# A change to a kernel

A Trainium2 kernel in Tile for eight cores. Each change is traced through the code before it is run; then its result is given, and at the end why.

## The inputs

From the reference program:

~~~python
kernel_name = 'mk_xattn_ffn_d1_seqx_r4_d6382c'
~~~

The reference program's inputs, by name, type and shape, before any split over the cores:

~~~text
x: bfloat16 [64, 128, 256]
ctx_1024: bfloat16 [64, 128, 256]
L0_xattn_Wq: bfloat16 [256, 16]
L0_xattn_bq: bfloat16 [16]
L0_xattn_Wout: bfloat16 [256, 256]
L0_xattn_bout: bfloat16 [256]
L0_ffn_w_gate: bfloat16 [704, 256]
L0_ffn_w_up: bfloat16 [704, 256]
L0_ffn_w_down: bfloat16 [256, 704]
~~~

## The kernel

This version passes the check below.

~~~python
import math
from contextlib import ExitStack
import ml_dtypes
import numpy as np
import concourse.bass as bass
import concourse.tile as tile
from concourse import mybir
from concourse.libnrt import PhysicalAddress, get_dma_mask_from_physical, logical_to_physical_core_id
BF = mybir.dt.bfloat16
F16 = mybir.dt.float16
F32 = mybir.dt.float32
U16 = mybir.dt.uint16
ALU = mybir.AluOpType
ACTF = mybir.ActivationFunctionType
AX = mybir.AxisListType
SHARD = ("core_a", "core_b", "hbm")
GROUPS = [list(range(8))]
K_TOP = int(2 * np.log(512))
NEG = -3.0e38
CQ = 16384.0 / 6.0
MAGIC = 1.5 * 2.0**32
def input_shard_spec():
    return {
        "x": (SHARD, None, None),
        "ctx_1024": (SHARD, None, None),
        "L0_ffn_w_down": (SHARD, None),
    }
def _tables():
    n = 128
    m = np.arange(n)
    freq = np.concatenate([np.arange(65), np.arange(1, 64)])
    is_sin = np.arange(n) >= 65
    ang = 2 * np.pi * np.outer(freq, m) / n
    cosm, sinm = np.cos(ang), np.sin(ang)
    H = np.where(is_sin[:, None], sinm, cosm)
    S = np.zeros((n, n))
    for f in range(1, 64):
        S[f, 64 + f] = 1
        S[64 + f, f] = 1
    g = np.where((freq == 0) | (freq == 64), 1.0, 2.0)[:, None] / n
    sgn = np.where(is_sin, 1.0, -1.0)[:, None]
    noedge = ((freq != 0) & (freq != 64))[:, None]
    M1 = g * cosm / 1024.0
    M2 = sgn * g * sinm / 1024.0 * noedge
    C1 = cosm
    C2 = -sgn * sinm * noedge
    Minv = g * H
    bf = np.concatenate([S.T, Minv.T, np.eye(n)], axis=1).astype(ml_dtypes.bfloat16)
    f32 = np.concatenate([M1, M2, C1, C2], axis=1).astype(np.float32)
    sel = np.zeros((128, 8, 128))
    for b in range(8):
        for k in range(128):
            sel[64 + b * 8 + k % 8, b, k] = 1
    sel = sel.astype(ml_dtypes.bfloat16)
    selt = np.ascontiguousarray(sel[64:].transpose(2, 1, 0))
    sel = sel.reshape(128, 1024)
    return np.ascontiguousarray(H.T).astype(ml_dtypes.bfloat16), bf, f32, sel, selt
def kernel(tc, ins, outs):
    nc = tc.nc
    out = outs[0]
    x, ctx = ins["x"], ins["ctx_1024"]
    ht_np, bf_np, f32_np, sel_np, selt_np = _tables()
    ht_dram = nc.inline_tensor(ht_np, name="tab_ht")
    bf_dram = nc.inline_tensor(bf_np, name="tab_bf")
    f32_dram = nc.inline_tensor(f32_np, name="tab_f32")
    sel_dram = nc.inline_tensor(sel_np, name="tab_sel")
    selt_dram = nc.inline_tensor(selt_np, name="tab_selt")
    ET = mybir.EngineType
    with (
        tc.sbuf_pool(name="cst", bufs=1) as cst,
        tc.sbuf_pool(name="wk", bufs=2) as wk,
        tc.sbuf_pool(name="sm", bufs=2) as sm,
        tc.psum_pool(name="px", bufs=2) as px,
        tc.psum_pool(name="pt", bufs=2) as pt,
        ExitStack() as tail,
    ):
        xt = cst.tile([128, 8, 256], BF, name="xt")
        ct = cst.tile([128, 8, 256], BF, name="ct")
        HT = cst.tile([128, 128], BF, name="HT")
        tb = cst.tile([128, 384], BF, name="tb")
        tf = cst.tile([128, 512], F32, name="tf")
        wq = cst.tile([128, 2, 16], BF, name="wq")
        wo = cst.tile([128, 2, 256], BF, name="wo")
        bq = cst.tile([1, 16], BF, name="bq")
        bo = cst.tile([1, 256], BF, name="bo")
        wraw = cst.tile([128, 704], BF, name="wraw")
        sel = cst.tile([128, 1024], BF, name="sel")
        hqa = cst.tile([128, 8, 768], BF, name="hqa")
        xr = x.rearrange("b m d -> m b d")
        cr = ctx.rearrange("b m d -> m b d")
        nc.sync.dma_start(xt[:, 0:2, :], xr[:, 0:2, :])
        nc.sync.dma_start(xt[:, 2:5, :], xr[:, 2:5, :])
        nc.scalar.dma_start(HT[:], ht_dram[:])
        nc.sync.dma_start(xt[:, 5:8, :], xr[:, 5:8, :])
        nc.scalar.dma_start(ct[:, 0:4, :], cr[:, 0:4, :])
        nc.sync.dma_start(ct[:, 4:8, :], cr[:, 4:8, :])
        nc.sync.dma_start(wq[:], ins["L0_xattn_Wq"].rearrange("(c k) h -> k c h", c=2))
        nc.sync.dma_start(bq[:], ins["L0_xattn_bq"].rearrange("(o h) -> o h", o=1))
        nc.sync.dma_start(tb[:], bf_dram[:])
        pid = nc.sync.partition_id()
        for name, off in (("L0_ffn_w_gate", 0), ("L0_ffn_w_up", 256)):
            wv = ins[name].rearrange("(b j) k -> j b k", j=16)
            for jj in range(2):
                nc.sync.dma_start(
                    wraw[jj * 44 : (jj + 1) * 44, off : off + 256],
                    wv[bass.ds(pid * 2 + jj, 1), :, :].rearrange("j b k -> (j b) k"),
                )
        nc.sync.dma_start(wraw[96:128, :], ins["L0_ffn_w_down"][:, :])
        nc.sync.dma_start(tf[:], f32_dram[:])
        nc.sync.dma_start(wo[:], ins["L0_xattn_Wout"].rearrange("(p l) c -> l p c", p=2))
        nc.sync.dma_start(bo[:], ins["L0_xattn_bout"].rearrange("(o h) -> o h", o=1))
        nc.sync.dma_start(sel[:], sel_dram[:])
        nc.sync.dma_start(hqa[:, :, 704:768], selt_dram[:])
        ST, MINVT, ID = (tb[:, k * 128 : (k + 1) * 128] for k in range(3))
        M1, M2, C1, C2 = (tf[:, k * 128 : (k + 1) * 128] for k in range(4))
        stack = ExitStack()
        pa = stack.enter_context(tc.psum_pool(name="pa", bufs=4))
        stack.enter_context(tc.manual_schedule(engines={ET.PE, ET.Activation, ET.DVE, ET.Pool}))
        avg = cst.tile([128, 128], BF, name="avg")
        nc.vector.memset(avg[:], 1.0 / 256.0)
        hot = cst.tile([128, 512], BF, name="hot")
        nc.vector.memset(hot[:], 0.0)
        epsc = cst.tile([128, 1], F32, name="epsc")
        nc.vector.memset(epsc[:], 1e-5)
        warm = cst.tile([1, 4], F32, name="warm")
        nc.scalar.activation(out=warm[:, 0:1], in_=epsc[0:1, :], func=ACTF.Sqrt)
        ones = cst.tile([8, 128], F32, name="ones")
        nc.vector.memset(ones[:], 1.0)
        onesb = cst.tile([1, 128], BF, name="onesb")
        nc.vector.memset(onesb[:], 0.0)
        nc.vector.memset(onesb[:, 64:128], 1.0)
        e0 = cst.tile([1, 128], BF, name="e0")
        nc.vector.memset(e0[:], 0.0)
        nc.vector.memset(e0[:, 0:1], 128.0)
        nhalf = cst.tile([128, 2], F32, name="nhalf")
        nc.gpsimd.memset(nhalf[:], -0.5)
        wl = cst.tile([128, 16, 44], BF, name="wl")
        nc.gpsimd.memset(wl[:], 0.0)
        wqn = cst.tile([128, 768], BF, name="wqn")
        nc.gpsimd.memset(wqn[:, 704:768], 0.0)
        def warmup(ps, n):
            for _ in range(n):
                nc.tensor.matmul(ps, lhsT=avg[:], rhs=hot[:, 0 : ps.shape[1]], start=True, stop=True, skip_group_check=True)
        w0 = px.tile([128, 512], F32, tag="x1", name="w0")
        warmup(w0[:], 7)
        st = cst.tile([128, 8, 6], F32, name="st")
        mv = cst.tile([128, 8, 2], F32, name="mv")
        sd = cst.tile([128, 8], F32, name="sd")
        rs = cst.tile([128, 8], F32, name="rs")
        hts = cst.tile([128, 8, 128], BF, name="hts")
        wqc = cst.tile([128, 2, 16], BF, name="wqc")
        cf = cst.tile([128, 2, 8, 128], BF, name="cf")
        xf = cst.tile([128, 2, 8, 128], BF, name="xf")
        P = {}
        def bn1(b):
            nc.vector.bn_stats(out=st[:, b, :], in_=xt[:, b, :])
        def ag1(b):
            nc.vector.bn_aggr(out=mv[:, b, :], in_=st[:, b, :])
        def sqrt1(q):
            bs = slice(q * 4, q * 4 + 4)
            nc.scalar.activation(out=sd[:, bs], in_=mv[:, bs, 1], func=ACTF.Sqrt, bias=epsc[:], scale=1.0)
        def rec1(q):
            bs = slice(q * 4, q * 4 + 4)
            nc.vector.reciprocal(out=rs[:, bs], in_=sd[:, bs])
        def hts1(b):
            nc.vector.tensor_scalar(out=hts[:, b, :], in0=HT[:], scalar1=rs[:, b : b + 1], scalar2=None, op0=ALU.mult)
        def dft(key, src, q, rhs):
            ps = [pa.tile([128, 512], F32, tag="d", name="dps") for kc in range(2)]
            for i in range(4):
                for kc in range(2):
                    nc.tensor.matmul(
                        ps[kc][:, i * 128 : (i + 1) * 128],
                        lhsT=src[:, q * 4 + i, kc * 128 : (kc + 1) * 128],
                        rhs=rhs(q * 4 + i),
                        start=True,
                        stop=True,
                    )
            P[key, q] = ps
        def dev(key, dst, q, kc, eng):
            o = dst[:, kc, q * 4 : (q + 1) * 4, :].rearrange("p b r -> p (b r)")
            (nc.scalar.copy if eng is nc.scalar else nc.vector.tensor_copy)(out=o, in_=P[key, q][kc][:])
        def project(src, w, dst):
            nc.tensor.matmul(
                dst, lhsT=e0[:], rhs=bq[:, None, :].to_broadcast([1, 8, 16]),
                start=True, stop=False, skip_group_check=True,
            )
            for b in range(8):
                for kc in range(2):
                    nc.tensor.matmul(
                        dst[:, b * 16 : (b + 1) * 16], lhsT=src[:, kc, b, :], rhs=w[:, kc, :],
                        start=False, stop=(kc == 1 and b == 7), skip_group_check=True,
                    )
        bn1(0)
        bn1(1)
        ag1(0)
        bn1(2)
        ag1(1)
        bn1(3)
        ag1(2)
        ag1(3)
        dft("c", ct, 0, lambda b: HT[:])
        sqrt1(0)
        dev("c", cf, 0, 0, nc.scalar)
        dev("c", cf, 0, 1, nc.scalar)
        dft("c", ct, 1, lambda b: HT[:])
        mps = pt.tile([128, 512], F32, tag="pt", name="mps")
        for kc in range(2):
            nc.tensor.matmul(mps[:, 0:16], lhsT=avg[:], rhs=wq[:, kc, :], start=(kc == 0), stop=(kc == 1))
        warmup(w0[:], 2)
        bn1(4)
        bn1(5)
        ag1(4)
        bn1(6)
        ag1(5)
        bn1(7)
        ag1(6)
        ag1(7)
        sqrt1(1)
        dev("c", cf, 1, 0, nc.scalar)
        dev("c", cf, 1, 1, nc.scalar)
        rec1(0)
        for b in range(4):
            hts1(b)
        rec1(1)
        for b in range(4, 8):
            hts1(b)
        dft("x", xt, 0, lambda b: hts[:, b, :])
        nc.vector.tensor_tensor(
            out=wqc[:], in0=wq[:], in1=mps[:, None, 0:16].to_broadcast([128, 2, 16]), op=ALU.subtract
        )
        dft("x", xt, 1, lambda b: hts[:, b, :])
        bps = px.tile([128, 512], F32, tag="x1", name="bps")
        project(cf, wq, bps[:, 0:128])
        warmup(w0[:], 1)
        dev("x", xf, 0, 1, nc.vector)
        dev("x", xf, 0, 0, nc.scalar)
        bsb = cst.tile([128, 128], BF, name="bsb")
        nc.scalar.copy(out=bsb[:].rearrange("r (p b) -> r p b", p=2), in_=bps[:, 0:128].rearrange("r (b p) -> r p b", p=2))
        b2ps = pt.tile([128, 512], F32, tag="pt", name="b2ps")
        nc.tensor.matmul(b2ps[:, 0:128], lhsT=ST, rhs=bsb[:], start=True, stop=True)
        dev("x", xf, 1, 1, nc.vector)
        dev("x", xf, 1, 0, nc.scalar)
        b2sb = cst.tile([128, 128], BF, name="b2sb")
        nc.scalar.copy(out=b2sb[:], in_=b2ps[:, 0:128])
        warmup(w0[:], 1)
        aps = px.tile([128, 512], F32, tag="x1", name="aps")
        project(xf, wqc, aps[:, 0:128])
        for k in range(2):
            nc.gpsimd.tensor_copy(
                out=wl[0:88, :, k * 16 : (k + 1) * 16],
                in_=wraw[0:88, k * 256 : (k + 1) * 256].rearrange("p (b j) -> p j b", j=16),
            )
        nc.gpsimd.tensor_copy(out=wl[96:128, :, :], in_=wraw[96:128, :].rearrange("p (b j) -> p j b", j=16))
        wa = cst.tile([128, 44], BF, name="wa")
        ws = cst.tile([128, 44], BF, name="ws")
        wr = cst.tile([128, 44], BF, name="wr")
        wt = cst.tile([128, 704], F16, name="wt")
        wtv = wt[:].rearrange("p (j b) -> p j b", b=44)
        wqv = wqn[:, 0:704].rearrange("p (j b) -> p j b", b=44)
        nc.vector.tensor_reduce(
            out=wa[:], in_=wl[:].rearrange("p j b -> p b j"), axis=AX.X, op=ALU.max, apply_absolute_value=True
        )
        nc.vector.tensor_scalar(
            out=ws[:], in0=wa[:], scalar1=16384.0 / 6.0, scalar2=16384.0 * 1e-12, op0=ALU.mult, op1=ALU.max
        )
        T = cst.tile([128, 2], F32, name="T")
        junk = cst.tile([128, 2, 128], F32, name="junk")
        for k, bb in enumerate((bsb, b2sb)):
            nc.vector.tensor_tensor_reduce(
                out=junk[:, k, :].rearrange("r (p b) -> r p b", p=2),
                in0=aps[:, 0:128].rearrange("r (b p) -> r p b", p=2),
                in1=bb[:].rearrange("r (p b) -> r p b", p=2), scale=1.0, scalar=0.0,
                op0=ALU.mult, op1=ALU.add, accum_out=T[:, k : k + 1],
            )
        cps = pt.tile([128, 512], F32, tag="pt", name="cps")
        w1 = pa.tile([128, 512], F32, tag="d", name="w1")
        warmup(w1[:], 1)
        nc.tensor.matmul(cps[0:1, 0:128], lhsT=T[:, 0:1], rhs=M1, start=True, stop=False)
        nc.tensor.matmul(cps[0:1, 0:128], lhsT=T[:, 1:2], rhs=M2, start=False, stop=True)
        with nc.allow_low_precision(reason="bf16 block scale"):
            nc.vector.reciprocal(out=wr[:], in_=ws[:])
        crow = cst.tile([1, 128], F32, name="crow")
        nc.vector.tensor_copy(out=crow[:], in_=cps[0:1, 0:128])
        call = cst.tile([8, 128], F32, name="call")
        with tc.collective(replica_groups=GROUPS, shared_outs=[call[:]], sems=1) as cc:
            inc = cc.remote_dma_broadcast_einops(call[:], crow[:], remote_sem=cc.sems[0], repeat="R p c -> S (R p) c")
            cc.wait_inc(cc.sems[0], inc, acquire=[call[:]])
        nps = [pa.tile([128, 512], F32, tag="d", name="nps") for p in range(2)]
        nx = cst.tile([128, 2, 257], BF, name="nx")
        nsum = cst.tile([128, 2], F32, name="nsum")
        bx = cst.tile([1, 257], BF, name="bx")
        bsum = cst.tile([1, 1], F32, name="bsum")
        for p in range(2):
            nc.tensor.matmul(nps[p][:, 0:256], lhsT=MINVT, rhs=wo[:, p, :], start=True, stop=True)
        nc.scalar.activation(out=warm[:, 1:2], in_=epsc[0:1, :], func=ACTF.Exp)
        for p in range(2):
            nc.scalar.activation(
                out=nx[:, p, 0:256], in_=nps[p][:, 0:256], func=ACTF.Copy, accum_out=nsum[:, p : p + 1]
            )
        nc.scalar.activation(out=bx[:, 0:256], in_=bo[:], func=ACTF.Copy, accum_out=bsum[:])
        nc.gpsimd.tensor_scalar(out=nx[:, :, 256], in0=nsum[:], scalar1=-1.0 / 256.0, scalar2=None, op0=ALU.mult)
        nc.gpsimd.tensor_scalar(out=bx[:, 256:257], in0=bsum[:], scalar1=-1.0 / 256.0, scalar2=None, op0=ALU.mult)
        nc.vector.tensor_tensor(
            out=wtv, in0=wl[:], in1=wr[:, None, :].to_broadcast([128, 16, 44]), op=ALU.mult
        )
        wtu = wt[:].bitcast(U16)
        nc.vector.tensor_scalar(out=wtu, in0=wtu, scalar1=255.0, scalar2=None, op0=ALU.add)
        nc.vector.tensor_scalar(out=wtu, in0=wtu, scalar1=0xFE00, scalar2=None, op0=ALU.bitwise_and)
        nc.vector.tensor_tensor(
            out=wqv, in0=wtv, in1=ws[:, None, :].to_broadcast([128, 16, 44]), op=ALU.mult
        )
        wtmp = cst.tile([128, 4, 128], BF, name="wtmp")
        for k in range(2):
            nc.gpsimd.tensor_copy(
                out=wtmp[0:88, k * 2 : (k + 1) * 2, :].rearrange("p c q -> p (c q)").rearrange("p (j b) -> p j b", b=16),
                in_=wqv[0:88, :, k * 16 : (k + 1) * 16],
            )
        warmup(w1[:], 4)
        sps = pt.tile([128, 512], F32, tag="pt", name="sps")
        cs = sps[:, 0:128]
        nc.tensor.matmul(cs, lhsT=ones[:], rhs=call[:], start=True, stop=True)
        warmup(w1[:], 3)
        wtp = pa.tile([128, 1024], BF, tag="d", name="wtp")
        for k in range(4):
            nc.tensor.transpose(wtp[:, k * 88 : (k + 1) * 88], wtmp[0:88, k, :], ID[0:88, 0:88])
        for ic in range(6):
            nc.tensor.transpose(
                wtp[:, 352 + ic * 32 : 352 + (ic + 1) * 32],
                wqn[96:128, ic * 128 : (ic + 1) * 128],
                ID[96:128, 96:128],
            )
        m8 = cst.tile([128, 16], F32, name="m8")
        c2 = cst.tile([128, 128], F32, name="c2")
        c3 = cst.tile([128, 128], F32, name="c3")
        nmx = cst.tile([128, 1], F32, name="nmx")
        ex = cst.tile([128, 3, 128], F32, name="ex")
        es = cst.tile([128, 4], F32, name="es")
        jk = cst.tile([128, 3, 128], F32, name="jk")
        nc.vector.max(out=m8[:, 0:8], in_=cs)
        nc.vector.tensor_scalar(out=nmx[:], in0=m8[:, 0:1], scalar1=-1.0, scalar2=None, op0=ALU.mult)
        nc.vector.match_replace(out=c2[:], in_to_replace=m8[:, 0:8], in_values=cs, imm_value=NEG)
        nc.scalar.activation(out=ex[:, 0, :], in_=cs, func=ACTF.Exp, bias=nmx[:], scale=1.0)
        nc.scalar.activation(out=warm[:, 2:3], in_=epsc[0:1, :], func=ACTF.Silu)
        nc.vector.max(out=m8[:, 8:16], in_=c2[:])
        nc.vector.memset(m8[:, K_TOP:16], NEG)
        nc.gpsimd.tensor_tensor(out=ex[:, 1, :], in0=ex[:, 0, :], in1=C1, op=ALU.mult)
        nc.gpsimd.tensor_tensor(out=ex[:, 2, :], in0=ex[:, 0, :], in1=C2, op=ALU.mult)
        nc.vector.match_replace(out=c3[:], in_to_replace=m8[:, 8:16], in_values=c2[:], imm_value=NEG)
        def top(k):
            nc.vector.scalar_tensor_tensor(
                out=jk[:, k, :], in0=c3[:], scalar=-1.0e38, in1=ex[:, k, :], op0=ALU.is_le, op1=ALU.mult,
                accum_out=es[:, k : k + 1],
            )
        uu = cst.tile([128, 2, 2, 128], BF, name="uu")
        nc.gpsimd.memset(uu[:, :, :, 0:64], 0.0)
        def mix(k):
            nc.vector.tensor_scalar(
                out=uu[:, k, :, 64:128], in0=(bsb, b2sb)[k][:].rearrange("r (p b) -> r p b", p=2),
                scalar1=es[:, k + 1 : k + 2], scalar2=es[:, 3:4], op0=ALU.mult, op1=ALU.mult,
            )
        xc = cst.tile([128, 8, 256], BF, name="xc")
        def xc1(b):
            nc.vector.tensor_scalar(
                out=xc[:, b, :], in0=xt[:, b, :], scalar1=mv[:, b, 0:1], scalar2=None, op0=ALU.subtract
            )
        wsh = cst.tile([128, 544], BF, name="wsh")
        nc.scalar.copy(out=wsh[:], in_=wtp[:, 0:544])
        wall = cst.tile([128, 8, 544], BF, name="wall")
        with tc.collective(replica_groups=GROUPS, shared_outs=[wall[:]], sems=1, stream="w") as cc:
            inc = cc.remote_dma_broadcast_einops(wall[:], wsh[:], remote_sem=cc.sems[0], repeat="R p f -> S p R f")
            cc.wait_inc(cc.sems[0], inc, acquire=[wall[:]])
        top(0)
        top(1)
        nc.vector.reciprocal(out=es[:, 3:4], in_=es[:, 0:1])
        top(2)
        mix(0)
        mix(1)
        xc1(0)
        ap_ = pt.tile([128, 512], F32, tag="pt", name="ap_")
        warmup(w1[:], 5)
        mp_ = pa.tile([128, 512], F32, tag="d", name="mp_")
        def amm(dst, c0, c1, k):
            for p in range(2):
                nc.tensor.matmul(
                    dst, lhsT=uu[:, k, p, :], rhs=nx[:, p, c0:c1],
                    start=False, stop=(k == 1 and p == 1), skip_group_check=True,
                )
        nc.tensor.matmul(
            ap_[:, 0:256], lhsT=onesb[:], rhs=bx[:, 0:256], start=True, stop=False, skip_group_check=True
        )
        nc.tensor.matmul(
            mp_[:, 0:1], lhsT=onesb[:], rhs=bx[:, 256:257], start=True, stop=False, skip_group_check=True
        )
        amm(mp_[:, 0:1], 256, 257, 0)
        amm(ap_[:, 0:256], 0, 256, 0)
        amm(mp_[:, 0:1], 256, 257, 1)
        amm(ap_[:, 0:256], 0, 256, 1)
        na = cst.tile([128, 1], F32, name="na")
        nc.vector.tensor_copy(out=na[:], in_=mp_[:, 0:1])
        Ac = cst.tile([128, 256], BF, name="Ac")
        nc.scalar.activation(
            out=Ac[:], in_=ap_[:, 0:256], func=ACTF.Identity, bias=na[:], scale=1.0
        )
        xc1(1)
        xc1(2)
        A = cst.tile([128, 256], BF, name="A")
        nc.vector.tensor_copy(out=A[64:128, :], in_=ap_[64:128, 0:256])
        nc.gpsimd.tensor_copy(out=wall[64:128, :, 512:544], in_=A[64:128, :].rearrange("p (r c) -> p r c", r=8))
        stack.close()
        pgu = tail.enter_context(tc.psum_pool(name="pgu", bufs=2))
        UNITS = ((0,), (1, 2), (3, 4), (5, 6), (7,))
        NU = len(UNITS)
        osb = [cst.tile([128, 256], BF, name=f"osb{b}") for b in range(8)]
        recv = [cst.tile([128, 7, 256], BF, name=f"recv{b}") for b in range(8)]
        V = {}
        def on(fn):
            def run(t, *a):
                if 0 <= t < NU:
                    fn(t, len(UNITS[t]), *a)
            return run
        def identity(ps, src, t, n, stop):
            b0 = UNITS[t][0]
            nc.tensor.matmul(
                ps, lhsT=ID, rhs=src[:, b0 : b0 + n, :].rearrange("p b d -> p (b d)"),
                start=True, stop=stop, skip_group_check=True,
            )
        @on
        def x1mm(t, n):
            x1 = px.tile([128, 512], F32, tag="x1", name="x1")
            identity(x1[:, 0 : n * 256], xc, t, n, False)
            for k, b in enumerate(UNITS[t]):
                nc.tensor.matmul(
                    x1[:, k * 256 : (k + 1) * 256],
                    lhsT=sel[:, b * 128 : (b + 1) * 128],
                    rhs=Ac[:],
                    start=False, stop=(k == n - 1), skip_group_check=True,
                )
            V["x1", t] = x1
        @on
        def bn(t, n):
            ss = sm.tile([128, n], F32, tag="ss", name="ss")
            for k in range(n):
                sj = wk.tile([128, 256], BF, tag="sj", name="sj")
                nc.scalar.activation(
                    out=sj[:], in_=V["x1", t][:, k * 256 : (k + 1) * 256], func=ACTF.Square, accum_out=ss[:, k : k + 1]
                )
            V["ss", t] = ss
        @on
        def rstd(t, n):
            ve = sm.tile([128, n], F32, tag="ve", name="ve")
            nc.gpsimd.tensor_scalar(
                out=ve[:], in0=V["ss", t][:], scalar1=CQ**-2 / 256.0, scalar2=CQ**-2 * 1e-5, op0=ALU.mult, op1=ALU.add
            )
            rs2 = sm.tile([128, n], F32, tag="rs2", name="rs2")
            nc.gpsimd.tensor_tensor(out=rs2[:], in0=ve[:], in1=nhalf[:, 0:n], op=ALU.pow)
            V["rs", t] = rs2
        @on
        def xq(t, n):
            q = wk.tile([128, n, 256], BF, tag="xq", name="xq")
            for k in range(n):
                nc.scalar.copy(
                    out=q[:, k, :].rearrange("p (j b) -> p j b", b=16),
                    in_=V["x1", t][:, k * 256 : (k + 1) * 256].rearrange("p (b j) -> p j b", j=16),
                )
            V["x", t] = q
        def q_red(key, t, n, nb, k0, k1):
            if k0 == 0:
                V[key + "a", t] = sm.tile([128, n, nb], BF, tag=key + "a", name="av")
            nc.vector.tensor_reduce(
                out=V[key + "a", t][:, k0:k1, :],
                in_=V[key, t][:, k0:k1, :].rearrange("p t (j b) -> p t b j", b=nb),
                axis=AX.X, op=ALU.max, apply_absolute_value=True,
            )
        def q_s(key, t, n, nb):
            s = sm.tile([128, n, nb], BF, tag=key + "s", name="s")
            nc.vector.tensor_scalar(
                out=s[:], in0=V[key + "a", t][:], scalar1=16384.0 / 6.0, scalar2=16384.0 * 1e-12,
                op0=ALU.mult, op1=ALU.max,
            )
            V[key + "s", t] = s
        def q_r(key, t, n, nb):
            r = sm.tile([128, n, nb], BF, tag=key + "r", name="r")
            with nc.allow_low_precision(reason="bf16 block scale"):
                nc.vector.reciprocal(out=r[:], in_=V[key + "s", t][:])
            V[key + "r", t] = r
            V[key + "t", t] = wk.tile([128, n, 16 * nb], F16, tag=key + "t", name="tt")
        def q_t(key, t, k, nb, eng):
            eng.tensor_tensor(
                out=V[key + "t", t][:, k, :].rearrange("p (j b) -> p j b", b=nb),
                in0=V[key, t][:, k, :].rearrange("p (j b) -> p j b", b=nb),
                in1=V[key + "r", t][:, k, None, :].to_broadcast([128, 16, nb]),
                op=ALU.mult,
            )
        def q_m(key, t):
            tu = V[key + "t", t][:].bitcast(U16)
            nc.vector.tensor_scalar(out=tu, in0=tu, scalar1=MAGIC, scalar2=-MAGIC, op0=ALU.add, op1=ALU.add)
        def q_o(key, t, k, nb, dst, eng):
            eng.tensor_tensor(
                out=dst.rearrange("p (j b) -> p j b", b=nb),
                in0=V[key + "t", t][:, k, :].rearrange("p (j b) -> p j b", b=nb),
                in1=V[key + "s", t][:, k, None, :].to_broadcast([128, 16, nb]),
                op=ALU.mult,
            )
        xred = on(lambda t, n: q_red("x", t, n, 16, 0, n))
        @on
        def xs(t, n):
            s = sm.tile([128, n, 16], BF, tag="xs", name="s")
            for k in range(n):
                nc.vector.tensor_scalar(
                    out=s[:, k, :], in0=V["xa", t][:, k, :], scalar1=V["rs", t][:, k : k + 1],
                    scalar2=16384.0 * 1e-12, op0=ALU.mult, op1=ALU.max,
                )
            V["xs", t] = s
        @on
        def xr(t, n):
            r0 = sm.tile([128, n, 16], F32, tag="xr0", name="r0")
            nc.vector.reciprocal(out=r0[:], in_=V["xs", t][:])
            r = sm.tile([128, n, 16], BF, tag="xr", name="r")
            for k in range(n):
                nc.vector.tensor_scalar(
                    out=r[:, k, :], in0=r0[:, k, :], scalar1=V["rs", t][:, k : k + 1], scalar2=1.0 / CQ,
                    op0=ALU.mult, op1=ALU.mult,
                )
            V["xr", t] = r
            V["xt", t] = wk.tile([128, n, 256], F16, tag="xt", name="tt")
        xmag = on(lambda t, n: q_m("x", t))
        hred = on(lambda t, n, k: q_red("h", t, n, 44, k, k + 1) if k < n else None)
        hs = on(lambda t, n: q_s("h", t, n, 44))
        hr = on(lambda t, n: q_r("h", t, n, 44))
        hmag = on(lambda t, n: q_m("h", t))
        @on
        def xt_(t, n, eng):
            for k in range(n):
                q_t("x", t, k, 16, eng)
        @on
        def xo(t, n, eng):
            xqq = wk.tile([128, n, 256], BF, tag="xqq", name="xqq")
            for k in range(n):
                q_o("x", t, k, 16, xqq[:, k, :], eng)
            V["xqq", t] = xqq
        @on
        def xtr(t, n):
            xtp = pt.tile([128, 1024], BF, tag="pt", name="xtp")
            for k in range(n):
                for kc in range(2):
                    s = k * 2 + kc
                    nc.tensor.transpose(xtp[:, s * 128 : (s + 1) * 128], V["xqq", t][:, k, kc * 128 : (kc + 1) * 128], ID)
            V["xtp", t] = xtp
        @on
        def xqT(t, n):
            q = wk.tile([128, n * 2, 128], BF, tag="xqT", name="xqT")
            nc.vector.tensor_copy(out=q[:].rearrange("p s q -> p (s q)"), in_=V["xtp", t][:, 0 : n * 256])
            V["xT", t] = q
            V["h", t] = wk.tile([128, n, 704], BF, tag="h", name="h")
        @on
        def gmm(t, n, c):
            if c >= 2 * n:
                return
            k, hf = divmod(c, 2)
            gu = pgu.tile([128, 2, 512], F32, tag="gu", name="gu")
            for w in range(2):
                for kc in range(2):
                    nc.tensor.matmul(
                        gu[:, w, 0:352],
                        lhsT=V["xT", t][:, k * 2 + kc, :],
                        rhs=wall[:, hf * 4 : (hf + 1) * 4, (w * 2 + kc) * 88 : (w * 2 + kc + 1) * 88],
                        start=(kc == 0),
                        stop=(kc == 1),
                    )
            V["gu", t, c] = gu
        @on
        def gact(t, n, c):
            if c >= 2 * n:
                return
            gu = V["gu", t, c]
            sg = wk.tile([128, 352], BF, tag="sg", bufs=4, name="sg")
            nc.scalar.activation(out=sg[:], in_=gu[:, 0, 0:352], func=ACTF.Silu)
            yv = wk.tile([128, 352], BF, tag="yv", bufs=4, name="yv")
            nc.scalar.copy(out=yv[:], in_=gu[:, 1, 0:352])
            V["sg", t, c] = sg, yv
        @on
        def gmul(t, n, c, eng):
            if c >= 2 * n:
                return
            k, hf = divmod(c, 2)
            sg, yv = V["sg", t, c]
            eng.tensor_tensor(out=V["h", t][:, k, hf * 352 : (hf + 1) * 352], in0=sg[:], in1=yv[:], op=ALU.mult)
        @on
        def ht(t, n, k):
            if k < n:
                q_t("h", t, k, 44, nc.vector)
        @on
        def ho(t, n, k):
            if k < n:
                q_o("h", t, k, 44, hqa[:, UNITS[t][k], 0:704], nc.vector)
        @on
        def ymm(t, n):
            y = px.tile([128, 512], F32, tag="x1", name="y")
            identity(y[:, 0 : n * 256], xt, t, n, False)
            V["y", t] = y
        @on
        def htr(t, n, k):
            if k >= n:
                return
            htp = pt.tile([128, 1024], BF, tag="pt", name="htp")
            for ic in range(6):
                nc.tensor.transpose(
                    htp[:, ic * 128 : (ic + 1) * 128], hqa[:, UNITS[t][k], ic * 128 : (ic + 1) * 128], ID
                )
            V["htp", t, k] = htp
        @on
        def hTe(t, n, k):
            if k >= n:
                return
            hT = wk.tile([128, 6, 128], BF, tag="hT", name="hT")
            m = 3 if t == NU - 1 else 6
            nc.scalar.copy(out=hT[:, 0:m, :].rearrange("p s q -> p (s q)"), in_=V["htp", t, k][:, 0 : m * 128])
            if m < 6:
                nc.vector.tensor_copy(out=hT[:, m:6, :].rearrange("p s q -> p (s q)"), in_=V["htp", t, k][:, m * 128 : 768])
            V["hT", t, k] = hT
        @on
        def down(t, n, k):
            if k >= n:
                return
            for ic in range(6):
                nc.tensor.matmul(
                    V["y", t][:, k * 256 : (k + 1) * 256],
                    lhsT=V["hT", t, k][:, ic, :],
                    rhs=wall[:, :, 352 + ic * 32 : 352 + (ic + 1) * 32],
                    start=False,
                    stop=(ic == 5),
                    skip_group_check=True,
                )
        @on
        def oev(t, n, k):
            if k < n:
                nc.scalar.copy(out=osb[UNITS[t][k]][:], in_=V["y", t][:, k * 256 : (k + 1) * 256])
        ov = out.rearrange("(r g) m d -> g m r d", r=8)
        def send(cc, *bs):
            for arm in tc.SwitchCoreId([mybir.EngineType.Pool, mybir.EngineType.SP], n=256):
                rank = arm.logical % 8
                root = arm.logical - rank
                phys = [logical_to_physical_core_id(root + q, arm.node_id_4, trn_type="TRN2") for q in range(8)]
                pa_ = PhysicalAddress.from_phys(phys[0], node_id=arm.node_id_4)
                masks = [get_dma_mask_from_physical(p, phys[0]) for p in phys]
                if rank == 0 and bs[0] == 0:
                    cc.wait_entry_barrier(synchronizes=[r[:] for r in recv])
                for i, b in enumerate(bs):
                    if rank == 0:
                        nc.sync.dma_start(ov[b][:, 0, :], osb[b][:])
                        inc = sum(bin(m).count("1") for m in masks[1:])
                        cc.wait_inc(cc.sems[b], inc, acquire=[recv[b][:]])
                        nc.sync.dma_start(ov[b][:, 1:8, :], recv[b][:])
                    else:
                        cc.remote_dma(
                            recv[b][:, rank - 1],
                            osb[b][:],
                            remote_sem=cc.sems[b],
                            pid=pa_.pnc,
                            routing_id=pa_.rid,
                            dma_engine_mask=masks[rank],
                            **({"local_sem": cc.sems[8 + i]} if len(bs) > 1 else {}),
                        )
                if len(bs) > 1 and rank:
                    for i, b in enumerate(bs):
                        cc.wait_inc(
                            cc.sems[8 + i], bin(masks[rank]).count("1"), acquire_for_writing=[osb[b][:]],
                            block_collective=True,
                        )
        ve_, gp_ = nc.vector, nc.gpsimd
        with (
            tc.collective(replica_groups=GROUPS, shared_outs=[r[:] for r in recv], sems=11, stream="o") as cc,
            tc.manual_schedule(engines={ET.PE, ET.Activation, ET.DVE, ET.Pool, ET.SP}),
        ):
            dm = pgu.tile([128, 2, 512], F32, tag="gu", name="dm")
            x1mm(0)
            bn(0)
            xq(0)
            rstd(0)
            x1mm(1)
            warmup(dm[:, 0, :], 4)
            xred(0)
            xq(1)
            bn(1)
            rstd(1)
            xc1(3)
            xs(0)
            xc1(4)
            xr(0)
            x1mm(2)
            warmup(dm[:, 0, :], 3)
            xt_(0, ve_)
            xmag(0)
            xo(0, ve_)
            xtr(0)
            warmup(dm[:, 0, :], 1)
            xred(1)
            xqT(0)
            xq(2)
            bn(2)
            rstd(2)
            xs(1)
            xr(1)
            gmm(0, 0)
            gact(0, 0)
            xt_(1, ve_)
            gmm(0, 1)
            gact(0, 1)
            xmag(1)
            xo(1, ve_)
            xtr(1)
            gmul(0, 0, ve_)
            xc1(5)
            gmul(0, 1, ve_)
            xqT(1)
            hred(0, 0)
            xc1(6)
            xc1(7)
            for t in range(NU):
                if t:
                    hred(t, 0)
                gmm(t + 1, 0)
                gact(t + 1, 0)
                gmm(t + 1, 1)
                ymm(t - 1)
                htr(t - 1, 0)
                hTe(t - 1, 0)
                x1mm(t + 3)
                xred(t + 2)
                gmul(t + 1, 0, gp_)
                gact(t + 1, 1)
                xs(t + 2)
                hred(t, 1)
                xr(t + 2)
                hs(t)
                xt_(t + 2, ve_)
                hr(t)
                xmag(t + 2)
                htr(t - 1, 1)
                down(t - 1, 0)
                hTe(t - 1, 1)
                gmul(t + 1, 1, gp_)
                ht(t, 0)
                ht(t, 1)
                xo(t + 2, gp_)
                gmm(t + 1, 2)
                down(t - 1, 1)
                gact(t + 1, 2)
                oev(t - 1, 0)
                gmul(t + 1, 2, gp_)
                hmag(t)
                ho(t, 0)
                gmm(t + 1, 3)
                gact(t + 1, 3)
                oev(t - 1, 1)
                xtr(t + 2)
                xqT(t + 2)
                gmul(t + 1, 3, gp_)
                xq(t + 3)
                bn(t + 3)
                rstd(t + 3)
                ho(t, 1)
                if 0 < t < NU - 1:
                    for b in UNITS[t - 1]:
                        send(cc, b)
            t = NU
            ymm(t - 1)
            htr(t - 1, 0)
            hTe(t - 1, 0)
            down(t - 1, 0)
            oev(t - 1, 0)
            send(cc, 5, 6, 7)
~~~

## The check

Each version is built for the chip and then run in the instruction-level simulator with its race detector on. The run must end, and the outputs must be finite and agree with the reference within bounds. A version can fail by a data race, a semaphore race, a deadlock, NaN or inf, wrong values, a read of memory that it has not written, or a refusal by the build. The simulator fills memory that was never written with NaN and refuses most reads of bytes that still belong to an earlier tile. Tile gives a tile its slot at its first write; tiles of one tag take their slots in the order in which the code first writes them, while other ready work may be reordered; a deadlock over slots is found when the kernel is built. The race detector takes semaphore waits and drains, with what follows from them, as order. Queue order serves between TensorE's matmuls and transposes, except in the row-tile case below; on another engine it does not order a compute instruction's write after an earlier compute instruction's read, whatever the distance. It also counts as data races, when nothing orders them, two engines on one PSUM bank and 32-partition quadrant, reads included; two matmuls from different row tiles of one tiling mode into one bank and quadrant; and two Pool instructions in which different Q7 cores both read or both write the same 16 partitions, the cores being counted from each operand's start partition. A wait on an engine's compute instruction covers its earlier compute instructions. Most reads of SBUF or PSUM bytes last written under another tensor's name are refused, padding included.

## Change 1, to the kernel above

~~~diff
--- before.py
+++ after.py
@@ -190,31 +190,40 @@
                         dst[:, b * 16 : (b + 1) * 16], lhsT=src[:, kc, b, :], rhs=w[:, kc, :],
                         start=False, stop=(kc == 1 and b == 7), skip_group_check=True,
                     )
+        sums = cst.tile([128, 2, 2], F32, name="sums")
+        m2 = cst.tile([128, 2], F32, name="m2")
+        sj0 = cst.tile([128, 256], BF, name="sj0")
+        def as1(i):
+            for f, func in enumerate((ACTF.Copy, ACTF.Square)):
+                nc.scalar.activation(out=sj0[:], in_=xt[:, 2 + i, :], func=func, accum_out=sums[:, f, i : i + 1])
         bn1(0)
+        as1(0)
         bn1(1)
+        as1(1)
         ag1(0)
-        bn1(2)
         ag1(1)
-        bn1(3)
-        ag1(2)
-        ag1(3)
         dft("c", ct, 0, lambda b: HT[:])
-        sqrt1(0)
-        dev("c", cf, 0, 0, nc.scalar)
-        dev("c", cf, 0, 1, nc.scalar)
         dft("c", ct, 1, lambda b: HT[:])
         mps = pt.tile([128, 512], F32, tag="pt", name="mps")
         for kc in range(2):
             nc.tensor.matmul(mps[:, 0:16], lhsT=avg[:], rhs=wq[:, kc, :], start=(kc == 0), stop=(kc == 1))
         warmup(w0[:], 2)
         bn1(4)
+        nc.vector.tensor_scalar(out=mv[:, 2:4, 0], in0=sums[:, 0, :], scalar1=1.0 / 256.0, scalar2=None, op0=ALU.mult)
+        ag1(4)
+        nc.vector.tensor_tensor(out=m2[:], in0=mv[:, 2:4, 0], in1=mv[:, 2:4, 0], op=ALU.mult)
         bn1(5)
-        ag1(4)
+        nc.vector.scalar_tensor_tensor(
+            out=mv[:, 2:4, 1], in0=sums[:, 1, :], scalar=1.0 / 256.0, in1=m2[:], op0=ALU.mult, op1=ALU.subtract
+        )
+        sqrt1(0)
+        ag1(5)
         bn1(6)
-        ag1(5)
         bn1(7)
         ag1(6)
         ag1(7)
+        dev("c", cf, 0, 0, nc.scalar)
+        dev("c", cf, 0, 1, nc.scalar)
         sqrt1(1)
         dev("c", cf, 1, 0, nc.scalar)
         dev("c", cf, 1, 1, nc.scalar)
@@ -234,15 +243,14 @@
         warmup(w0[:], 1)
         dev("x", xf, 0, 1, nc.vector)
         dev("x", xf, 0, 0, nc.scalar)
+        dev("x", xf, 1, 0, nc.scalar)
         bsb = cst.tile([128, 128], BF, name="bsb")
         nc.scalar.copy(out=bsb[:].rearrange("r (p b) -> r p b", p=2), in_=bps[:, 0:128].rearrange("r (b p) -> r p b", p=2))
         b2ps = pt.tile([128, 512], F32, tag="pt", name="b2ps")
         nc.tensor.matmul(b2ps[:, 0:128], lhsT=ST, rhs=bsb[:], start=True, stop=True)
         dev("x", xf, 1, 1, nc.vector)
-        dev("x", xf, 1, 0, nc.scalar)
         b2sb = cst.tile([128, 128], BF, name="b2sb")
         nc.scalar.copy(out=b2sb[:], in_=b2ps[:, 0:128])
-        warmup(w0[:], 1)
         aps = px.tile([128, 512], F32, tag="x1", name="aps")
         project(xf, wqc, aps[:, 0:128])
         for k in range(2):
@@ -377,7 +385,7 @@
         mix(1)
         xc1(0)
         ap_ = pt.tile([128, 512], F32, tag="pt", name="ap_")
-        warmup(w1[:], 5)
+        warmup(w1[:], 3)
         mp_ = pa.tile([128, 512], F32, tag="d", name="mp_")
         def amm(dst, c0, c1, k):
             for p in range(2):
@@ -408,7 +416,7 @@
         nc.gpsimd.tensor_copy(out=wall[64:128, :, 512:544], in_=A[64:128, :].rearrange("p (r c) -> p r c", r=8))
         stack.close()
         pgu = tail.enter_context(tc.psum_pool(name="pgu", bufs=2))
-        UNITS = ((0,), (1, 2), (3, 4), (5, 6), (7,))
+        UNITS = ((0,), (1, 2), (3, 4), (5,), (6,), (7,))
         NU = len(UNITS)
         osb = [cst.tile([128, 256], BF, name=f"osb{b}") for b in range(8)]
         recv = [cst.tile([128, 7, 256], BF, name=f"recv{b}") for b in range(8)]
@@ -449,11 +457,14 @@
         def rstd(t, n):
             ve = sm.tile([128, n], F32, tag="ve", name="ve")
             nc.gpsimd.tensor_scalar(
-                out=ve[:], in0=V["ss", t][:], scalar1=CQ**-2 / 256.0, scalar2=CQ**-2 * 1e-5, op0=ALU.mult, op1=ALU.add
+                out=ve[:], in0=V["ss", t][:], scalar1=1.0 / 256.0, scalar2=1e-5, op0=ALU.mult, op1=ALU.add
             )
             rs2 = sm.tile([128, n], F32, tag="rs2", name="rs2")
             nc.gpsimd.tensor_tensor(out=rs2[:], in0=ve[:], in1=nhalf[:, 0:n], op=ALU.pow)
+            rsc = sm.tile([128, n], F32, tag="rsc", name="rsc")
+            nc.gpsimd.tensor_scalar(out=rsc[:], in0=rs2[:], scalar1=1.0 / CQ, scalar2=None, op0=ALU.mult)
             V["rs", t] = rs2
+            V["rsc", t] = rsc
         @on
         def xq(t, n):
             q = wk.tile([128, n, 256], BF, tag="xq", name="xq")
@@ -508,20 +519,14 @@
             for k in range(n):
                 nc.vector.tensor_scalar(
                     out=s[:, k, :], in0=V["xa", t][:, k, :], scalar1=V["rs", t][:, k : k + 1],
-                    scalar2=16384.0 * 1e-12, op0=ALU.mult, op1=ALU.max,
+                    scalar2=6e-12, op0=ALU.mult, op1=ALU.max,
                 )
             V["xs", t] = s
         @on
         def xr(t, n):
             r0 = sm.tile([128, n, 16], F32, tag="xr0", name="r0")
             nc.vector.reciprocal(out=r0[:], in_=V["xs", t][:])
-            r = sm.tile([128, n, 16], BF, tag="xr", name="r")
-            for k in range(n):
-                nc.vector.tensor_scalar(
-                    out=r[:, k, :], in0=r0[:, k, :], scalar1=V["rs", t][:, k : k + 1], scalar2=1.0 / CQ,
-                    op0=ALU.mult, op1=ALU.mult,
-                )
-            V["xr", t] = r
+            V["xr", t] = r0
             V["xt", t] = wk.tile([128, n, 256], F16, tag="xt", name="tt")
         xmag = on(lambda t, n: q_m("x", t))
         hred = on(lambda t, n, k: q_red("h", t, n, 44, k, k + 1) if k < n else None)
@@ -529,9 +534,15 @@
         hr = on(lambda t, n: q_r("h", t, n, 44))
         hmag = on(lambda t, n: q_m("h", t))
         @on
-        def xt_(t, n, eng):
+        def xt_(t, n):
             for k in range(n):
-                q_t("x", t, k, 16, eng)
+                nc.vector.scalar_tensor_tensor(
+                    out=V["xt", t][:, k, :].rearrange("p (j b) -> p j b", b=16),
+                    in0=V["x", t][:, k, :].rearrange("p (j b) -> p j b", b=16),
+                    scalar=V["rsc", t][:, k : k + 1],
+                    in1=V["xr", t][:, k, None, :].to_broadcast([128, 16, 16]),
+                    op0=ALU.mult, op1=ALU.mult,
+                )
         @on
         def xo(t, n, eng):
             xqq = wk.tile([128, n, 256], BF, tag="xqq", name="xqq")
@@ -547,9 +558,11 @@
                     nc.tensor.transpose(xtp[:, s * 128 : (s + 1) * 128], V["xqq", t][:, k, kc * 128 : (kc + 1) * 128], ID)
             V["xtp", t] = xtp
         @on
-        def xqT(t, n):
+        def xqT(t, n, eng):
             q = wk.tile([128, n * 2, 128], BF, tag="xqT", name="xqT")
-            nc.vector.tensor_copy(out=q[:].rearrange("p s q -> p (s q)"), in_=V["xtp", t][:, 0 : n * 256])
+            (nc.scalar.copy if eng is nc.scalar else nc.vector.tensor_copy)(
+                out=q[:].rearrange("p s q -> p (s q)"), in_=V["xtp", t][:, 0 : n * 256]
+            )
             V["xT", t] = q
             V["h", t] = wk.tile([128, n, 704], BF, tag="h", name="h")
         @on
@@ -574,9 +587,9 @@
                 return
             gu = V["gu", t, c]
             sg = wk.tile([128, 352], BF, tag="sg", bufs=4, name="sg")
-            nc.scalar.activation(out=sg[:], in_=gu[:, 0, 0:352], func=ACTF.Silu)
+            nc.scalar.activation(out=sg[:], in_=gu[:, 0, 0:352], func=ACTF.Silu, scale=CQ)
             yv = wk.tile([128, 352], BF, tag="yv", bufs=4, name="yv")
-            nc.scalar.copy(out=yv[:], in_=gu[:, 1, 0:352])
+            nc.scalar.mul(out=yv[:], in_=gu[:, 1, 0:352], mul=CQ)
             V["sg", t, c] = sg, yv
         @on
         def gmul(t, n, c, eng):
@@ -659,9 +672,9 @@
                             pid=pa_.pnc,
                             routing_id=pa_.rid,
                             dma_engine_mask=masks[rank],
-                            **({"local_sem": cc.sems[8 + i]} if len(bs) > 1 else {}),
+                            **({"local_sem": cc.sems[8 + i]} if bs[0] == 5 else {}),
                         )
-                if len(bs) > 1 and rank:
+                if bs[0] == 5 and rank:
                     for i, b in enumerate(bs):
                         cc.wait_inc(
                             cc.sems[8 + i], bin(masks[rank]).count("1"), acquire_for_writing=[osb[b][:]],
@@ -685,17 +698,17 @@
             rstd(1)
             xc1(3)
             xs(0)
-            xc1(4)
             xr(0)
+            xt_(0)
             x1mm(2)
             warmup(dm[:, 0, :], 3)
-            xt_(0, ve_)
+            xc1(4)
             xmag(0)
             xo(0, ve_)
             xtr(0)
             warmup(dm[:, 0, :], 1)
+            xqT(0, ve_)
             xred(1)
-            xqT(0)
             xq(2)
             bn(2)
             rstd(2)
@@ -703,46 +716,50 @@
             xr(1)
             gmm(0, 0)
             gact(0, 0)
-            xt_(1, ve_)
+            xt_(1)
             gmm(0, 1)
             gact(0, 1)
             xmag(1)
             xo(1, ve_)
             xtr(1)
             gmul(0, 0, ve_)
-            xc1(5)
             gmul(0, 1, ve_)
-            xqT(1)
+            xqT(1, ve_)
             hred(0, 0)
-            xc1(6)
-            xc1(7)
             for t in range(NU):
-                if t:
-                    hred(t, 0)
+                xred(t + 2)
                 gmm(t + 1, 0)
                 gact(t + 1, 0)
                 gmm(t + 1, 1)
+                if t:
+                    hred(t, 0)
                 ymm(t - 1)
                 htr(t - 1, 0)
                 hTe(t - 1, 0)
+                if t == 0:
+                    xc1(5)
+                    xc1(6)
+                    xc1(7)
                 x1mm(t + 3)
-                xred(t + 2)
                 gmul(t + 1, 0, gp_)
                 gact(t + 1, 1)
                 xs(t + 2)
+                xr(t + 2)
+                xt_(t + 2)
                 hred(t, 1)
-                xr(t + 2)
+                xmag(t + 2)
+                xo(t + 2, gp_)
+                xq(t + 3)
                 hs(t)
-                xt_(t + 2, ve_)
                 hr(t)
-                xmag(t + 2)
                 htr(t - 1, 1)
                 down(t - 1, 0)
                 hTe(t - 1, 1)
+                bn(t + 3)
                 gmul(t + 1, 1, gp_)
+                rstd(t + 3)
                 ht(t, 0)
                 ht(t, 1)
-                xo(t + 2, gp_)
                 gmm(t + 1, 2)
                 down(t - 1, 1)
                 gact(t + 1, 2)
@@ -750,19 +767,15 @@
                 gmul(t + 1, 2, gp_)
                 hmag(t)
                 ho(t, 0)
+                xtr(t + 2)
                 gmm(t + 1, 3)
+                xqT(t + 2, nc.scalar)
                 gact(t + 1, 3)
                 oev(t - 1, 1)
-                xtr(t + 2)
-                xqT(t + 2)
                 gmul(t + 1, 3, gp_)
-                xq(t + 3)
-                bn(t + 3)
-                rstd(t + 3)
                 ho(t, 1)
-                if 0 < t < NU - 1:
-                    for b in UNITS[t - 1]:
-                        send(cc, b)
+                if 0 < t < 4:
+                    send(cc, *UNITS[t - 1])
             t = NU
             ymm(t - 1)
             htr(t - 1, 0)
~~~

### Trace

1. The hunks, in the diff's order:
   - Statistics: new `sums`, `m2`, `sj0` and `as1`. `bn1(2)`, `bn1(3)`, `ag1(2)` and `ag1(3)` go, and three DVE instructions fill `mv[:, 2:4, :]`. `sqrt1(0)` and the `dev("c", cf, 0, ...)` copies move later.
   - `dev("x", xf, 1, 0)` moves ahead of `bsb`. One `warmup(w0)` goes, and a warmup on `w1` shrinks to 3.
   - `UNITS` becomes six units, with 5, 6 and 7 single.
   - `rstd` drops CQ and adds `rsc` (pool `sm`). `xs` floor becomes 6e-12. `xr` returns `r0` in F32. `xt_` becomes `scalar_tensor_tensor`.
   - `xqT` takes an engine. `gact` scales by CQ.
   - `send` tests `bs[0] == 5`.
   - Before the loop, `xt_(0)` moves above `x1mm(2)`, `xc1(4)` moves below it, and `xqT(0)` moves.
   - The loop body is reordered, `xc1(5..7)` go under `t == 0`, and sends run for t = 1..3.

2. Statistics: are `mv[:, 2, :]` and `mv[:, 3, :]` complete before use? `as1(i)` writes `sums[:, f, i : i + 1]` for f = 0 (Copy) and f = 1 (Square), so all four columns are written. The mean is `sums[:, 0, :]` / 256. The variance is `sums[:, 1, :]` × (1/256) − `m2`, in that operand order. Both come ahead of `sqrt1(0)` and `rec1(0)` in the code. `st[:, 2:4]` is no longer written, and nothing reads it. The operands are SBUF F32, legal on DVE. `sj0` is overwritten by successive ACT instructions and never read. The accumulator overwrites its output, as the per-instruction sum of `nsum` also needs. Values close.

3. Does the new ACT/DVE crossing cycle? ACT: `as1(0)`, `as1(1)`, `sqrt1(0)`, dev c0, `sqrt1(1)`, dev c1. DVE: `bn1(0)`, `bn1(1)`, `ag1(0)`, `ag1(1)`, `bn1(4)`, the mean (waits on `as1`), ..., the variance, the rest, `rec1(0)`. ACT's first wait on DVE comes after all of `as1`, which needs only the DMA of `xt[:, 2:5, :]`. PE takes four `pa` slots for c0 and c1; x0 needs c0's two back, which the dev copies release without needing x0. No cycle.

4. The `xf` move: `dev("x", xf, 1, 0)` waits for `dft("x", xt, 1)`, which PE issues before `project(cf, ...)`. `bsb` waits for that later project, so ACT's order matches PE's. `aps` reuses `w0`'s `px` slot, whose last use is the remaining warmup. Closed.

5. Scale algebra: formerly the multiplier was rs·CQ/(amax·rs·CQ)/CQ = 1/(CQ·amax). Now `rsc` = rs/CQ and `xr` = 1/(amax·rs), so the product is again 1/(CQ·amax). `xqq` is smaller by CQ, which `scale=CQ` and `mul=CQ` restore on gate and up. The floor 6e-12 times CQ is 16384e-12, as before. The bf16 rounding of `xs` falls at different points since CQ is not a power of two; that is a small rounding change.

6. Units and `px` slots (two): x1(0), x1(1), x1(2) come before the loop, x1(3) at t = 0, then y(0), x1(4) at t = 1, y(1), x1(5) at t = 2, and y(2) to y(5). y(0) follows the reads of x1(2); x1(4) follows `xq(3)` and `bn(3)` at t = 0; y(1) follows `oev(0, 0)` at t = 1. Each release stands earlier on ACT. Closed. `recv` and `osb` remain eight each, and the sends cover 0, (1,2), (3,4), then (5,6,7): all eight batches once. `local_sem` and its waits are guarded by the same test, so semaphores 8 to 10 match.

7. Now each `x1mm` against its `xc` writers. `identity` reads `src[:, b0 : b0 + n, :]` with `src = xc`. Unit 0 reads batch 0, written by `xc1(0)`. Unit 1 reads 1 and 2, written by `xc1(1)` and `xc1(2)` before `stack.close()`. Unit 2 is `(3, 4)`, so `x1mm(2)` reads `xc[:, 3:5, :]`.

8. Who writes batch 4 before that read? The after-text runs `xc1(3)`, `xs(0)`, `xr(0)`, `xt_(0)`, `x1mm(2)`, `warmup(dm[:, 0, :], 3)`, `xc1(4)`. The old line `xc1(4)` stood between `xs(0)` and `xr(0)`, ahead of `x1mm(2)`; the `-xc1(4)` and `+xc1(4)` lines move it past. `xc` is `cst.tile([128, 8, 256], BF, name="xc")`, bufs=1, with no memset, and `xc1` is its only writer.

9. Can the dependency tracker repair that? Dependencies follow the traced order: the matmul's read of batch 4 is recorded before the write, so `xc1(4)` becomes a write after a read and waits for `x1mm(2)`. PE and DVE are also both inside `manual_schedule`. There is therefore no wait making the matmul follow the write, and the inverse order is enforced. It is not a race but a certain read of bytes nobody has written. The tile already holds its slot from `xc1(0)`, so no slot deadlock arises.

10. Consequence: the identity matmul streams 512 columns, of which 256..511 are batch 4, NaN-filled. If the run went on, the NaN would enter `x1` for batch 4, then `ss`, `xq` and `wall`'s products, and reach `osb[4]`. The read itself comes first.

11. Remaining places: `xc1(5..7)` stand before `x1mm(3)` at t = 0, which reads only batch 5; `x1mm(4)` and `x1mm(5)` come later. `xqT(t + 2, nc.scalar)` waits for `xtr`, which waits for Pool's `xo(t + 2, gp_)`; before it in the body, Pool's only wait on ACT is for `gact(t + 1, 0)`, earlier on ACT. `rsc` has two slots; at t = 0 `rstd(3)` takes unit 1's, whose `xt_(1)` stands before the loop. These close.

12. Weighing: one fault, certain on every schedule: `x1mm(2)` reads `xc[:, 4, :]` before `xc1(4)` writes it. The forecast is a failure by a read of memory never written, with NaN in the x1 bank as its symptom if the simulator only reports values.

Verdict before the run: it reads memory that it has not written, or goes out of bounds (chance of passing: 3 in 100).

### Result

The version read memory that it had not written, or went out of bounds.

~~~text
concourse.bass_interp.WorkerFailure: Worker process crashed during simulation: 1 (exit code 1), 2 (exit code 1), 3 (exit code 1), 4 (exit code 1), 5 (exit code 1), 6 (exit code 1), 7 (exit code 1), 8 (exit code 1)
Worker 1 raised RuntimeError: Attempt to read data for sbuf tensor xc_403 (id: 62) accessed memory that's partially uninitialized
(The other workers' errors are in this exception's `raised`, and on stderr.)
~~~

## Trying a fix

Steps 8 and 9 of the trace found this fault. The tensor `xc_403` in worker 1's message is the tile `xc`, and its "partially uninitialized" part is batch 4. The repair is to put `xc1(4)` ahead of `x1mm(2)`.

~~~diff
--- before.py
+++ after.py
@@ -701,7 +701,7 @@
             xr(0)
             xt_(0)
+            xc1(4)
             x1mm(2)
             warmup(dm[:, 0, :], 3)
-            xc1(4)
             xmag(0)
             xo(0, ve_)
~~~

Both batches of unit 2 are now written before their read, and `xt_(0)` keeps its early place. Units 3, 4 and 5 read batches 5, 6 and 7, written at t = 0 before `x1mm(3)`. The move adds no tile or count, and `xc1(4)` waits on nothing issued later. What remains is what the first fault hid: the changed rounding around `xs` and `xr`, and the regrouped sends. Slots and engine orders recount as closed, so a pass is likely. Chance of passing: 85 in 100.

The patched version passed the check.

The pass confirms the cause: with `xc1(4)` ahead of `x1mm(2)` the unwritten read is gone, and no second fault appeared behind it in the simulator; the patched version was not run on a chip. It cures the fault. It gives up only the change's later place for that write, below the warmups. The old place between `xs(0)` and `xr(0)` also precedes the read. No hunk was tested alone.

## Why change 1 failed

The checker's rule decides the case: most reads of bytes that nothing has written are refused, this matmul's among them. Tile takes its dependencies from the order in which the code traces the accesses, so a writer traced after a read can only wait for it. Before the change `xc1(4)` stood between `xs(0)` and `xr(0)`, and the matmul depended on that write.

A chip would be harmed as well: the matmul would take whatever bytes lie there as batch 4's centred input to the FFN, and the FFN's result goes into that batch's output. (The residual's `x` part comes from `xt`, in `ymm`.) No chip was run.

The trace in hindsight. Steps 7 and 8 decided it: they matched `xc[:, 3:5, :]` with its writers and found batch 4's after the read. Step 9's "a certain read of bytes nobody has written" agrees with the result.

Step 6 holds: `ymm(t - 1)` does nothing at t = 0, so the order is x1(0), x1(1), x1(2), x1(3), y(0), x1(4). With two `px` slots y(0) takes the slot of x1(2), and x1(4) that of x1(3).

Step 3's "ACT's first wait on DVE" is true only of the instructions it lists: the earlier `warm` Sqrt already waits for the DVE memset of `epsc`. That memset waits for nothing on ACT, so the step's conclusion stands.

The patched version's pass settles the doubts closed in steps 2 to 6 and 11 as far as the simulator goes.

To carry over. When a change moves a producer of one slice below other calls, expand the slice that each of those calls reads, here for `UNITS[2] = (3, 4)`, and check that every batch in it is written earlier in the traced code.
